# A change to a kernel

A Trainium2 kernel in raw Bass for eight cores. Each change is traced through the code before it is run; then its result is given, and at the end why.

## The inputs

From the reference program:

~~~python
kernel_name = 'mk_seq_postln_d1_jaxref_r4_d6ad85'
_drawn_inputs = setup_inputs
def setup_inputs(seed: int=0):
    np.random.seed(seed)
    _w = jnp.asarray
    def _L0_attn_setup():
        import jax, jax.numpy as jnp
        import numpy as np
        B, S, D = (8, 512, 256)
        key = jax.random.key(seed)
        kx, kw, kb = jax.random.split(key, 3)
        x = jax.random.normal(kx, (B, S, D), dtype=jnp.float32)
        W = jax.random.normal(kw, (3 * D, D), dtype=jnp.float32) * (1.0 / np.sqrt(D))
        b = jax.random.normal(kb, (3 * D,), dtype=jnp.float32) * 0.01
        return {'x': x, 'W': W, 'b': b}
    _L0_attn_in = _L0_attn_setup()
    def _L0_ffn_setup():
        import jax, jax.numpy as jnp
        import numpy as np
        EMB = 256
        FF = 4 * EMB
        def _ternary(w):
            scale = jnp.maximum(jnp.mean(jnp.abs(w)), 1e-08)
            w_t = jnp.clip(jnp.round(w / scale), -1.0, 1.0)
            return w + jax.lax.stop_gradient(w_t - w)
        key = jax.random.key(seed)
        kx, k1, k2, kb1, kb2 = jax.random.split(key, 5)
        x = jax.random.normal(kx, (4, 512, EMB), dtype=jnp.float32)
        lim1 = 1.0 / np.sqrt(EMB)
        lim2 = 1.0 / np.sqrt(FF)
        W1 = jax.random.uniform(k1, (FF, EMB), jnp.float32, -lim1, lim1)
        b1 = jax.random.uniform(kb1, (FF,), jnp.float32, -lim1, lim1)
        W2 = jax.random.uniform(k2, (EMB, FF), jnp.float32, -lim2, lim2)
        b2 = jax.random.uniform(kb2, (EMB,), jnp.float32, -lim2, lim2)
        return {'x': x, 'W1': W1, 'b1': b1, 'W2': W2, 'b2': b2}
    _L0_ffn_in = _L0_ffn_setup()
    _d = {'L0_attn_x': _L0_attn_in['x'], 'L0_attn_W': _L0_attn_in['W'], 'L0_attn_b': _L0_attn_in['b'], 'L0_ffn_W1': _L0_ffn_in['W1'], 'L0_ffn_b1': _L0_ffn_in['b1'], 'L0_ffn_W2': _L0_ffn_in['W2'], 'L0_ffn_b2': _L0_ffn_in['b2']}
    _x0 = _d['L0_attn_x']
    _d['L0_attn_x'] = jax.random.normal(jax.random.fold_in(jax.random.key(seed), 1), (8, 1024, 256), dtype=_x0.dtype)
    del _x0
    return _d
def setup_inputs(seed=0):
    import zlib
    import numpy as np
    out = dict(_drawn_inputs(seed))
    spreads = {}
    factors = {'L0_attn_b': 4.936, 'L0_ffn_b1': 23.028, 'L0_ffn_b2': 64.0}
    for name, (base, spread) in spreads.items():
        noise = np.random.default_rng([zlib.crc32(name.encode()), seed]).standard_normal(out[name].shape)
        drawn = base * np.exp(spread * noise) if base else spread * noise
        out[name] = jnp.asarray(drawn.astype(out[name].dtype))
    for name, factor in factors.items():
        out[name] = (out[name] * factor).astype(out[name].dtype)
    return out
~~~

## The kernel

This version passes the check below.

~~~python
from contextlib import ExitStack
import concourse.bass as bass
from concourse import mybir
ALU = mybir.AluOpType
ACT = mybir.ActivationFunctionType
F32 = mybir.dt.float32
F32R = mybir.dt.float32r
AX_X = mybir.AxisListType.X
CORES = 8
P = 128
HALF = 512
LN_EPS = 1e-5
MIN_SCALE = 1e-8
W1, W2 = 0, 1
def postln_block_kernel(nc, x, x_t, w_qk, w_v, cols, rows, w1_t, w2_t, out):
    S, D = x.shape
    DC = D // P
    TILES = S // P
    NH = S // HALF
    TPH = HALF // P
    FF = w1_t.shape[2]
    FC = FF // P
    U = NH * FC
    DV = D + 2
    SCALE = 1.0 / D
    L = 2 * TILES
    assert D & (D - 1) == 0 and NH == 2 and DC == 2 and TILES == 8 and FC == 8
    PIECES = [(0, HALF // 2), (HALF // 2, HALF), (HALF, S)]
    def pieces_for(last_column):
        return len([a for a, _ in PIECES if a < last_column])
    with ExitStack() as ctx:
        def sb(name, shape, dt=F32):
            return ctx.enter_context(nc.sbuf_tensor(name, shape, dt))
        def sem(name):
            return ctx.enter_context(nc.semaphore(name))
        ones = sb("ones", [P, P])
        neg_half, eps, zero = sb("neg_half", [P, 1]), sb("eps", [P, 1]), sb("zero", [P, 1])
        gelu_of_zero = sb("gelu_of_zero", [P, 1])
        column = sb("column", [P, FC + P])
        b1_col, identity = column[:, 0:FC], column[:, FC:]
        b2_row = sb("b2_row", [P, D])
        bqk = sb("bqk", [P, DC])
        g_bias, v_bias = sb("g_bias", [P, DC]), sb("v_bias", [P, DV])
        m_hi, m_lo = sb("m_hi", [P, DC, D], F32R), sb("m_lo", [P, DC, D], F32R)
        wv_hi, wv_lo = sb("wv_hi", [P, DC, DV], F32R), sb("wv_lo", [P, DC, DV], F32R)
        w1 = sb("w1", [P, DC, FF], F32R)
        w2 = sb("w2", [P, FC, D], F32R)
        tern = [w1[:].rearrange("p a b -> p (a b)"), w2[:].rearrange("p a b -> p (a b)")]
        PARTS = 4
        PART = D * FF // P // PARTS
        abs_part, part_sum = sb("abs_part", [P, 2, PARTS]), sb("part_sum", [P, 2, 2])
        scale, cut = sb("scale", [P, 2]), sb("cut", [P, 2])
        CONSTS = 6
        xt_hi, xt_lo = sb("xt_hi", [P, DC, S], F32R), sb("xt_lo", [P, DC, S], F32R)
        g_hi, g_lo = sb("g_hi", [P, DC, S], F32R), sb("g_lo", [P, DC, S], F32R)
        v_scaled, v_hl = sb("v_scaled", [P, D]), sb("v_hl", [P, TILES, 2, D], F32R)
        p_f = sb("p_f", [P, 2, S])
        p_hi, p_lo = sb("p_hi", [P, TILES, S], F32R), sb("p_lo", [P, TILES, S], F32R)
        x1 = sb("x1", [P, TILES, D])
        s_max, s_bias = sb("s_max", [P, TILES]), sb("s_bias", [P, TILES])
        p_sum, p_rsum = sb("p_sum", [P, TILES]), sb("p_rsum", [P, TILES])
        stats, mean_var = sb("stats", [P, L, 6]), sb("mean_var", [P, L, 2])
        var_eps, neg_mean = sb("var_eps", [P, L]), sb("neg_mean", [P, L])
        rstd, shift = sb("rstd", [P, L]), sb("shift", [P, L])
        xt_raw = p_f[:].rearrange("p h (c n) -> p h c n", c=DC)
        h_f = p_f[:].rearrange("p a (c n) -> p (a c) n", n=HALF)
        RH = 4
        with ExitStack() as early:
            def sb_early(name, shape):
                return early.enter_context(nc.sbuf_tensor(name, shape, F32))
            abs_w = sb_early("abs_w", [P, 2, D * FF // P])
            wqk = sb_early("wqk", [P, DC, 2 * D + 2])
            wv_raw = sb_early("wv_raw", [P, DC, D])
            tern_raw = sb_early("tern_raw", [P, 2, D * FF // P])
            v_f = sb_early("v_f", [P, TILES, DV])
        wq, bq_bk, wk = wqk[:, :, 0:D], wqk[:, :, D:D + 2], wqk[:, :, D + 2:]
        wq_b = wqk[:, :, 0:D + 2]
        x1t_hi, x1t_lo = sb("x1t_hi", [P, NH, DC, HALF], F32R), sb("x1t_lo", [P, NH, DC, HALF], F32R)
        h0_hi, h0_lo = sb("h0_hi", [P, FC, HALF], F32R), sb("h0_lo", [P, FC, HALF], F32R)
        def second_half_in(p_part):
            return p_part[:].rearrange("p a (b n) -> p (a b) n", n=HALF)[:, 0:FC, :]
        h_hi, h_lo = [h0_hi[:], second_half_in(p_hi)], [h0_lo[:], second_half_in(p_lo)]
        psum = ctx.enter_context(nc.psum_tensor("psum", [P, 8, HALF], F32))
        SCORE_PAIRS = 3
        def ps_scores(j):
            return psum[:, 2 * (j % SCORE_PAIRS):2 * (j % SCORE_PAIRS) + 2, :]
        ps_m = psum[:, 0:DC, 0:D + 2]
        ps_bias = psum[:, 2, 0:2 * DC].rearrange("p (c z) -> p c z", z=2)
        ps_g = [psum[:, bank, :] for bank in (4, 5, 7, 6)]
        ps_v = [psum[:, bank, 0:DV] for bank in (6, 7, 2, 7, 6, 7, 6, 7)]
        ps_sums = psum[:, 6, 0:2]
        ACC = [7, 4, 6, 5, 7, 4, 6, 7, 4, 6, 7, 4, 6, 7, 4, 6]
        ps_acc = [psum[:, bank, :] for bank in ACC]
        def used_before(k):
            return max([n + 1 for n in range(k) if ACC[n] == ACC[k]])
        ps_t = psum[:, 2:2 + DC, :]
        UP = [0, 1, 5]
        ps_h = [psum[:, UP[u % len(UP)], :] for u in range(U)]
        wqk_loaded = [sem(f"wqk_loaded{f}") for f in range(DC)]
        wv_loaded, bv_loaded, b2_loaded, cols_loaded = sem("wv_loaded"), sem("bv_loaded"), sem("b2_loaded"), sem("cols_loaded")
        xt_loaded = [sem(f"xt_loaded{n}") for n in range(len(PIECES))]
        tern_loaded = [sem("w1_loaded"), sem("w2_loaded")]
        x_loaded = [sem(f"x_loaded{h}") for h in range(NH)]
        out_stored = sem("out_stored")
        const_set, bqk_set, dot_set = sem("const_set"), sem("bqk_set"), sem("dot_set")
        m_psum, bias_psum = sem("m_psum"), sem("bias_psum")
        m_hi_act, m_hi_dve, m_lo_set = sem("m_hi_act"), sem("m_hi_dve"), sem("m_lo_set")
        wv_hi_set, wv_lo_set, wb_hi_set, wb_lo_set, bias_set = sem("wv_hi_set"), sem("wv_lo_set"), sem("wb_hi_set"), sem("wb_lo_set"), sem("bias_set")
        sign_set, abs_set, abs_summed, abs_psum = sem("sign_set"), sem("abs_set"), sem("abs_summed"), sem("abs_psum")
        scale_set, cut_set, tern_set = sem("scale_set"), sem("cut_set"), sem("tern_set")
        xt_hi_set, xt_lo_set = sem("xt_hi_set"), sem("xt_lo_set")
        g_psum, g_hi_set, g_lo_set = sem("g_psum"), sem("g_hi_set"), sem("g_lo_set")
        v_psum, v_taken, v_scaled_set = sem("v_psum"), sem("v_taken"), sem("v_scaled_set")
        v_hi_set, v_lo_set = sem("v_hi_set"), sem("v_lo_set")
        s_psum, max_set, bias_ready = sem("s_psum"), sem("max_set"), sem("bias_ready")
        exp_done, rsum_set = sem("exp_done"), sem("rsum_set")
        p_hi_set, p_lo_set = sem("p_hi_set"), sem("p_lo_set")
        acc_psum, low_added, acc_free = sem("acc_psum"), sem("low_added"), sem("acc_free")
        stats_set, mv_set = sem("stats_set"), sem("mv_set")
        eps_set, rstd_set, shift_set = sem("eps_set"), sem("rstd_set"), sem("shift_set")
        normed_act, normed_dve = sem("normed_act"), sem("normed_dve")
        b2_added = sem("b2_added")
        t_psum, t_hi_set, t_lo_set = sem("t_psum"), sem("t_hi_set"), sem("t_lo_set")
        h_psum, gelu_done = sem("h_psum"), sem("gelu_done")
        h_hi_act, h_hi_dve, h_lo_set = sem("h_hi_act"), sem("h_hi_dve"), sem("h_lo_set")
        x_view = x.rearrange("(p i) d -> p i d", p=P)
        out_view = out.rearrange("(p i) d -> p i d", p=P)
        def norms_by_act(count):
            return len([k for k in range(count) if k not in NORM_BY_DVE])
        def wait_normed(engine, count):
            engine.wait_ge(normed_act, norms_by_act(count))
            engine.wait_ge(normed_dve, count - norms_by_act(count))
        block = ctx.enter_context(nc.Block())
        @block.sync
        def _(sp):
            for f in range(DC):
                sp.dma_start(wqk[:, f, :], w_qk[:, f, :]).then_inc(wqk_loaded[f], 16)
            for n, (a, b) in enumerate(PIECES):
                half, first = a // HALF, a % HALF
                some = slice(first, first + b - a)
                sp.dma_start(xt_raw[:, half, :, some], x_t[half, :, :, some]).then_inc(xt_loaded[n], 16)
                if n == 1:
                    sp.dma_start(wv_raw[:], w_v).then_inc(wv_loaded, 16)
            sp.dma_start(v_bias[:, 0:D], rows[:, 0:D].broadcast_to([P, D])).then_inc(bv_loaded, 16)
            sp.dma_start(tern_raw[:, W1, :], w1_t.rearrange("p a b -> p (a b)")).then_inc(tern_loaded[W1], 16)
            sp.dma_start(tern_raw[:, W2, :], w2_t.rearrange("p a b -> p (a b)")).then_inc(tern_loaded[W2], 16)
            for h in range(NH):
                tiles = slice(h * TPH, (h + 1) * TPH)
                sp.dma_start(x1[:, tiles, :], x_view[:, tiles, :]).then_inc(x_loaded[h], 16)
            sp.dma_start(column[:], cols).then_inc(cols_loaded, 16)
            sp.dma_start(b2_row[:], rows[:, D:].broadcast_to([P, D])).then_inc(b2_loaded, 16)
            stores = 0
            for tiles in STORES:
                wait_normed(sp, TILES + tiles.stop)
                sp.dma_start(out_view[:, tiles, :], x1[:, tiles, :]).then_inc(out_stored, 16)
                stores += 1
            sp.wait_ge(out_stored, 16 * stores)
        @block.tensor
        def _(pe):
            def products(dst, terms, start=True, stop=True):
                for n, (lhs, rhs) in enumerate(terms):
                    last = nc.tensor.matmul(dst, lhs, rhs, start=start and n == 0,
                                            stop=stop and n == len(terms) - 1)
                return last
            def split_terms(l_hi, l_lo, r_hi, r_lo):
                return [(l_lo, r_hi), (l_hi, r_lo), (l_hi, r_hi)]
            def setup():
                pe.wait_ge(const_set, 1)
                for n in range(WARM_UP):
                    products(psum[:, 7, 0:P], [(ones[:], ones[:])])
                for f in range(DC):
                    pe.wait_ge(wqk_loaded[f], 16)
                    for c in range(DC):
                        last = nc.tensor.matmul(ps_m[:, c, :], wk[:, f, c * P:(c + 1) * P], wq_b[:, f, :],
                                                start=f == 0, stop=f == DC - 1)
                last.then_inc(m_psum, 1)
                for c in range(DC):
                    last = products(ps_bias[:, c, :], [(wq[:, f, c * P:(c + 1) * P], bq_bk[:, f, :])
                                                       for f in range(DC)])
                last.then_inc(bias_psum, 1)
            def values(j):
                rows_j = slice(j * P, (j + 1) * P)
                pe.wait_ge(xt_lo_set, pieces_for((j + 1) * P))
                if j == 0:
                    pe.wait_ge(wv_lo_set, 1)
                    pe.wait_ge(wb_lo_set, 1)
                elif j == 2:
                    pe.wait_ge(bias_set, 1)
                elif j == 3:
                    pe.wait_ge(v_taken, 2)
                elif j == TPH:
                    pe.wait_ge(scale_set, W1 + 1)
                elif j > TPH:
                    pe.wait_ge(g_lo_set, min(DC + j - TPH, NH * DC))
                    if j == TILES - 1:
                        pe.wait_ge(v_taken, j - 1)
                products(ps_v[j], [t for k in range(DC) for t in split_terms(
                    xt_hi[:, k, rows_j], xt_lo[:, k, rows_j], wv_hi[:, k, :], wv_lo[:, k, :])]).then_inc(v_psum, 1)
            def g_unit(u):
                half, c = u // DC, u % DC
                pe.wait_ge(xt_lo_set, pieces_for((half + 1) * HALF))
                if half:
                    pe.wait_ge(v_taken, TPH + c)
                columns = slice(half * HALF, (half + 1) * HALF)
                m_c = slice(c * P, (c + 1) * P)
                for k in range(DC):
                    if u == 0:
                        pe.wait_ge([m_hi_act, m_hi_dve][k], 1)
                    products(ps_g[u], [(m_hi[:, k, m_c], part[:, k, columns]) for part in (xt_lo, xt_hi)],
                             start=k == 0, stop=False)
                for k in range(DC):
                    if u == 0:
                        pe.wait_ge(m_lo_set, k + 1)
                    last = nc.tensor.matmul(ps_g[u], m_lo[:, k, m_c], xt_hi[:, k, columns], start=False,
                                            stop=k == DC - 1)
                last.then_inc(g_psum, 1)
            def scores(j):
                rows_j = slice(j * P, (j + 1) * P)
                if j % TPH == 0:
                    pe.wait_ge(g_lo_set, DC * (j // TPH + 1))
                if j == 0:
                    pe.wait_ge(xt_lo_set, len(PIECES))
                if j == 1:
                    pe.wait_ge(v_taken, 3)
                if j >= SCORE_PAIRS:
                    pe.wait_ge(exp_done, j - SCORE_PAIRS + 1)
                for half in range(NH):
                    columns = slice(half * HALF, (half + 1) * HALF)
                    last = products(ps_scores(j)[:, half, :], [t for k in range(DC) for t in split_terms(
                        g_hi[:, k, rows_j], g_lo[:, k, rows_j], xt_hi[:, k, columns], xt_lo[:, k, columns])])
                last.then_inc(s_psum, 1)
            def totals(n):
                if n == W1:
                    pe.wait_ge(bqk_set, 2)
                pe.wait_ge(abs_summed, n + 1)
                pe.wait_ge(v_taken, [1, 7][n])
                products(ps_sums, [(ones[:], part_sum[:, n, :])]).then_inc(abs_psum, 1)
            def mix_part(i, js):
                rows_i = slice(i * P, (i + 1) * P)
                if 0 in js:
                    if i == 0:
                        pe.wait_ge(v_taken, TILES)
                    elif i == 2:
                        pe.wait_ge(scale_set, W2 + 1)
                    elif i < 4:
                        pe.wait_ge(exp_done, TILES - SCORE_PAIRS + 1)
                    else:
                        pe.wait_ge(acc_free, used_before(i))
                for j in js:
                    if i == 0:
                        pe.wait_ge(p_lo_set, j + 1)
                        pe.wait_ge(v_lo_set, j + 1)
                    high = (ps_acc[i], p_hi[:, j, rows_i], v_hl[:, j, :, :])
                    low = (ps_acc[i][:, 0:D], p_lo[:, j, rows_i], v_hl[:, j, 0, :])
                    if j == 0:
                        nc.tensor.matmul(*high, start=True, stop=False)
                        nc.tensor.matmul(*low, start=False, stop=False)
                    else:
                        nc.tensor.matmul(*low, start=False, stop=False)
                        last = nc.tensor.matmul(*high, start=False, stop=j == TILES - 1)
                if TILES - 1 in js:
                    last.then_inc(acc_psum, 1)
            def mix(i):
                mix_part(i, range(TILES))
            def first_mixes():
                for js in (range(TILES - 3), [TILES - 3], [TILES - 2], [TILES - 1]):
                    for i in range(FIRST):
                        mix_part(i, js)
            def transpose_half(half):
                wait_normed(pe, TPH * (half + 1))
                if half:
                    pe.wait_ge(t_lo_set, DC)
                else:
                    pe.wait_ge(cols_loaded, 16)
                    pe.wait_ge(exp_done, TILES)
                for c in range(DC):
                    for i in range(TPH):
                        last = nc.tensor.transpose(ps_t[:, c, i * P:(i + 1) * P],
                                                   x1[:, half * TPH + i, c * P:(c + 1) * P], identity[:])
                    last.then_inc(t_psum, 1)
            def up(u):
                half, f = u // FC, u % FC
                if f == 0:
                    pe.wait_ge(t_lo_set, DC * (half + 1))
                if u == 0:
                    pe.wait_ge(tern_set, 2 * PARTS)
                if u == 2:
                    pe.wait_ge(acc_free, 4)
                if u >= len(UP):
                    pe.wait_ge(gelu_done, u - len(UP) + 1)
                products(ps_h[u], [(w1[:, k, f * P:(f + 1) * P], part[:, half, k, :])
                                   for part in (x1t_lo, x1t_hi) for k in range(DC)]).then_inc(h_psum, 1)
            def down_part(t, fs):
                half, tokens = t // TPH, slice((t % TPH) * P, (t % TPH + 1) * P)
                k = TILES + t
                if 0 in fs:
                    pe.wait_ge(acc_free, used_before(k))
                for f in fs:
                    if t % TPH == 0:
                        pe.wait_ge(h_lo_set, half * FC + f + 1)
                    last = products(ps_acc[k][:, 0:D], [(h_lo[half][:, f, tokens], w2[:, f, :]),
                                                        (h_hi[half][:, f, tokens], w2[:, f, :])],
                                    start=f == 0, stop=f == FC - 1)
                if FC - 1 in fs:
                    last.then_inc(acc_psum, 1)
            def down(t):
                down_part(t, range(FC))
            def ups(units):
                for u in units:
                    up(u)
            setup()
            g_unit(0); g_unit(1)
            values(0); values(1); values(2)
            scores(0); values(3)
            totals(W1); scores(1)
            values(4); g_unit(2); scores(2)
            g_unit(3); values(5); scores(3)
            scores(4)
            values(6); scores(5)
            values(7); scores(6)
            totals(W2); scores(7)
            first_mixes()
            for i in range(FIRST, 5):
                mix(i)
            mix_part(5, range(5)); transpose_half(0); mix_part(5, range(5, TILES))
            mix(6); ups([0]); mix(7); ups([1, 2, 3, 4, 5])
            transpose_half(1)
            ups([6, 7]); down_part(0, range(5))
            ups([8, 9, 10]); down_part(0, range(5, FC))
            down(1)
            ups([11, 12]); down(2)
            ups([13, 14, 15]); down(3)
            for t in range(TPH, TILES):
                down(t)
        @block.scalar
        def _(act):
            def xt_high(n):
                a, b = PIECES[n]
                act.wait_ge(xt_loaded[n], 16)
                nc.scalar.activation(xt_hi[:, :, a:b], xt_raw[:, a // HALF, :, a % HALF:a % HALF + b - a],
                                     ACT.Copy).then_inc(xt_hi_set, 1)
            def setup():
                xt_high(0)
                xt_high(1)
                act.wait_ge(wv_loaded, 16)
                nc.scalar.activation(wv_hi[:, :, 0:D], wv_raw[:], ACT.Copy).then_inc(wv_hi_set, 1)
                act.wait_ge(m_psum, 1)
                nc.scalar.activation(m_hi[:, 0, :], ps_m[:, 0, 0:D], ACT.Copy, scale=SCALE).then_inc(m_hi_act, 1)
                xt_high(2)
            def sign(n):
                act.wait_ge(tern_loaded[n], 16)
                nc.scalar.activation(tern[n], tern_raw[:, n, :], ACT.Sign).then_inc(sign_set, 1)
            def sums(n, parts):
                act.wait_ge(tern_loaded[n], 16)
                for k in parts:
                    some = slice(k * PART, (k + 1) * PART)
                    nc.scalar.activation(abs_w[:, n, some], tern_raw[:, n, some], ACT.Abs,
                                         accum_out=abs_part[:, n, k:k + 1]).then_inc(abs_set, 1)
            def g_high(u):
                half, c = u // DC, u % DC
                act.wait_ge(bias_set, 1)
                act.wait_ge(g_psum, u + 1)
                nc.scalar.activation(g_hi[:, c, half * HALF:(half + 1) * HALF], ps_g[u], ACT.Identity,
                                     bias=g_bias[:, c:c + 1]).then_inc(g_hi_set, 1)
            def exponentials(j):
                if j >= 2:
                    act.wait_ge(p_lo_set, j - 1)
                act.wait_ge(bias_ready, j + 1)
                nc.scalar.activation(p_f[:, j % 2, :], ps_scores(j), ACT.Exp, bias=s_bias[:, j:j + 1],
                                     accum_out=p_sum[:, j:j + 1]).then_inc(exp_done, 1)
            def p_high(j):
                act.wait_ge(exp_done, j + 1)
                nc.scalar.activation(p_hi[:, j, :], p_f[:, j % 2, :], ACT.Copy).then_inc(p_hi_set, 1)
            def v_high(j):
                act.wait_ge(rsum_set, j + 1)
                nc.scalar.activation(v_hl[:, j, 0, :], v_f[:, j, 0:D], ACT.Copy,
                                     scale=p_rsum[:, j:j + 1]).then_inc(v_hi_set, 1)
            def normalise(k):
                i = k % TILES
                act.wait_ge(shift_set, norms_by_act(k + 1))
                nc.scalar.activation(x1[:, i, :], x1[:, i, :], ACT.Identity, bias=shift[:, k:k + 1],
                                     scale=rstd[:, k:k + 1]).then_inc(normed_act, 1)
            def t_high(half):
                act.wait_ge(tern_set, 2 * PARTS)
                for c in range(DC):
                    act.wait_ge(t_psum, DC * half + c + 1)
                    nc.scalar.activation(x1t_hi[:, half, c, :], ps_t[:, c, :], ACT.Copy).then_inc(t_hi_set, 1)
            def gelu(u):
                act.wait_ge(h_psum, u + 1)
                if u >= RH:
                    act.wait_ge(h_lo_set, u - RH + 1)
                if u == 0:
                    act.wait_ge(p_lo_set, TILES)
                nc.scalar.activation(h_f[:, u % RH, :], ps_h[u], ACT.Gelu,
                                     bias=b1_col[:, u % FC:u % FC + 1]).then_inc(gelu_done, 1)
            def h_high(u):
                act.wait_ge(gelu_done, u + 1)
                act.wait_ge(acc_psum, TILES if u >= FC else 1)
                nc.scalar.activation(h_hi[u // FC][:, u % FC, :], h_f[:, u % RH, :], ACT.Copy).then_inc(h_hi_act, 1)
            def load_gelu():
                act.wait_ge(const_set, CONSTS)
                nc.scalar.activation(gelu_of_zero[:], zero[:], ACT.Gelu)
            def gelus(units):
                for u in units:
                    gelu(u)
                    if u - 1 in H_HIGH_ACT and u != units[0]:
                        h_high(u - 1)
                if units[-1] in H_HIGH_ACT:
                    h_high(units[-1])
            setup()
            g_high(0)
            g_high(1)
            sums(W1, range(PARTS))
            sign(W1)
            for j in range(TILES):
                exponentials(j)
                if j == 1:
                    g_high(DC)
                if j:
                    v_high(j - 1)
                p_high(j)
                if j == 0:
                    sign(W2)
                elif j <= PARTS:
                    sums(W2, [j - 1])
                if j == 1:
                    g_high(DC + 1)
            v_high(TILES - 1)
            load_gelu()
            for k in range(3):
                normalise(k)
            t_high(0)
            normalise(4)
            normalise(5)
            gelus([0])
            normalise(6)
            gelus([1, 2, 3, 4])
            t_high(1)
            gelus([5, 6, 7])
            gelus([8, 9, 10])
            normalise(8)
            gelus([11, 12])
            normalise(9)
            gelus([13, 14, 15])
            normalise(10)
            normalise(11)
        @block.vector
        def _(dve):
            def xt_low(n):
                a, b = PIECES[n]
                dve.wait_ge(xt_hi_set, n + 1)
                nc.vector.tensor_tensor(xt_lo[:, :, a:b], xt_raw[:, a // HALF, :, a % HALF:a % HALF + b - a],
                                        xt_hi[:, :, a:b].bitcast(F32), ALU.subtract).then_inc(xt_lo_set, 1)
            def setup():
                nc.vector.memset(ones[:], 1.0).then_inc(const_set, 1)
                nc.vector.memset(neg_half[:], -0.5).then_inc(const_set, 1)
                nc.vector.memset(eps[:], LN_EPS).then_inc(const_set, 1)
                nc.vector.memset(zero[:], 0.0).then_inc(const_set, 1)
                nc.vector.memset(part_sum[:], 0.0).then_inc(const_set, 1)
                nc.vector.memset(v_bias[:, D:DV], 0.0).then_inc(const_set, 1)
                for f in range(DC):
                    dve.wait_ge(wqk_loaded[f], 16)
                nc.vector.tensor_tensor(bqk[:], bq_bk[:, :, 0], bq_bk[:, :, 1], ALU.mult).then_inc(bqk_set, 1)
                dve.wait_ge(const_set, CONSTS)
                dve.wait_ge(bqk_set, 1)
                nc.vector.tensor_reduce(part_sum[:, W1, 1:2], bqk[:], AX_X, ALU.add).then_inc(bqk_set, 1)
                xt_low(0)
                xt_low(1)
                dve.wait_ge(m_psum, 1)
                nc.vector.tensor_scalar(m_hi[:, 1, :], ps_m[:, 1, 0:D], SCALE, None, ALU.mult).then_inc(m_hi_dve, 1)
                dve.wait_ge(m_hi_act, 1)
                dve.wait_ge(m_hi_dve, 1)
                for k in range(DC):
                    nc.vector.scalar_tensor_tensor(m_lo[:, k, :], ps_m[:, k, 0:D], SCALE, m_hi[:, k, :].bitcast(F32),
                                                   ALU.mult, ALU.subtract).then_inc(m_lo_set, 1)
                nc.vector.tensor_scalar(wv_hi[:, :, D:DV], ps_m[:, :, D:D + 2], SCALE, None, ALU.mult).then_inc(wb_hi_set, 1)
                dve.wait_ge(wb_hi_set, 1)
                nc.vector.scalar_tensor_tensor(wv_lo[:, :, D:DV], ps_m[:, :, D:D + 2], SCALE,
                                               wv_hi[:, :, D:DV].bitcast(F32), ALU.mult, ALU.subtract).then_inc(wb_lo_set, 1)
                dve.wait_ge(bias_psum, 1)
                nc.vector.tensor_scalar(g_bias[:], ps_bias[:, :, 1], SCALE, None, ALU.mult).then_inc(bias_set, 1)
                dve.wait_ge(wv_hi_set, 1)
                nc.vector.tensor_tensor(wv_lo[:, :, 0:D], wv_raw[:], wv_hi[:, :, 0:D].bitcast(F32),
                                        ALU.subtract).then_inc(wv_lo_set, 1)
            def dot_bias():
                dve.wait_ge(abs_psum, W1 + 1)
                nc.vector.tensor_scalar(v_bias[:, D:D + 1], ps_sums[:, 1:2], SCALE, None, ALU.mult).then_inc(dot_set, 1)
                dve.wait_ge(dot_set, 1)
                dve.wait_ge(v_taken, 3)
                nc.vector.tensor_scalar(v_f[:, 0:3, D], v_f[:, 0:3, D], v_bias[:, D:D + 1], None,
                                        ALU.add).then_inc(dot_set, 1)
            def take_values(j):
                if j == 0:
                    dve.wait_ge(bv_loaded, 16)
                    dve.wait_ge(const_set, CONSTS)
                dve.wait_ge(v_psum, j + 1)
                nc.vector.tensor_tensor(v_f[:, j, :], ps_v[j], v_bias[:], ALU.add).then_inc(v_taken, 1)
            def g_low(u):
                half, c = u // DC, u % DC
                columns = slice(half * HALF, (half + 1) * HALF)
                dve.wait_ge(g_hi_set, u + 1)
                nc.vector.scalar_tensor_tensor(g_lo[:, c, columns], ps_g[u], g_bias[:, c:c + 1],
                                               g_hi[:, c, columns].bitcast(F32), ALU.add, ALU.subtract).then_inc(g_lo_set, 1)
            def abs_sums(n):
                dve.wait_ge(abs_set, PARTS * (n + 1))
                nc.vector.tensor_reduce(part_sum[:, n, 0:1], abs_part[:, n, :], AX_X, ALU.add).then_inc(abs_summed, 1)
            def thresholds(n):
                dve.wait_ge(abs_psum, n + 1)
                nc.vector.tensor_scalar(scale[:, n:n + 1], ps_sums[:, 0:1], 1.0 / (D * FF), MIN_SCALE,
                                        ALU.mult, ALU.max).then_inc(scale_set, 1)
                dve.wait_ge(scale_set, n + 1)
                nc.vector.tensor_scalar(cut[:, n:n + 1], scale[:, n:n + 1], 0.5, None, ALU.mult).then_inc(cut_set, 1)
            def ternary(n, part):
                dve.wait_ge(cut_set, n + 1)
                dve.wait_ge(sign_set, n + 1)
                some = slice(part * PART, (part + 1) * PART)
                nc.vector.scalar_tensor_tensor(tern[n][:, some], abs_w[:, n, some], cut[:, n:n + 1],
                                               tern[n][:, some].bitcast(F32), ALU.is_gt, ALU.mult).then_inc(tern_set, 1)
            def row_max(j):
                dve.wait_ge(s_psum, j + 1)
                nc.vector.tensor_reduce(s_max[:, j:j + 1], ps_scores(j).rearrange("p a n -> p (a n)"),
                                        AX_X, ALU.max, negate=True).then_inc(max_set, 1)
            def exp_bias(j):
                t = v_f[:, j, D:D + 1]
                if j == 0:
                    dve.wait_ge(dot_set, 2)
                dve.wait_ge(v_taken, j + 1)
                dve.wait_ge(max_set, j + 1)
                nc.vector.scalar_tensor_tensor(s_bias[:, j:j + 1], s_max[:, j:j + 1], t, t,
                                               ALU.subtract, ALU.add).then_inc(bias_ready, 1)
            def softmax_sums(j):
                dve.wait_ge(exp_done, j + 1)
                nc.vector.reciprocal(p_rsum[:, j:j + 1], p_sum[:, j:j + 1]).then_inc(rsum_set, 1)
            def p_low(j):
                dve.wait_ge(p_hi_set, j + 1)
                nc.vector.tensor_tensor(p_lo[:, j, :], p_f[:, j % 2, :], p_hi[:, j, :].bitcast(F32),
                                        ALU.subtract).then_inc(p_lo_set, 1)
            def add_low(k):
                i = k % TILES
                if i % TPH == 0:
                    dve.wait_ge(x_loaded[i // TPH], 16)
                dve.wait_ge(acc_psum, k + 1)
                nc.vector.tensor_tensor(x1[:, i, :], ps_acc[k][:, D:], x1[:, i, :], ALU.add).then_inc(low_added, 1)
            def add_rest(k):
                i = k % TILES
                if k < TILES:
                    dve.wait_ge(low_added, k + 1)
                else:
                    dve.wait_ge(b2_added, i + 1)
                    dve.wait_ge(acc_psum, k + 1)
                nc.vector.tensor_tensor(x1[:, i, :], ps_acc[k][:, 0:D], x1[:, i, :], ALU.add).then_inc(acc_free, 1)
            def norm_stats(k):
                dve.wait_ge(acc_free, k + 1)
                nc.vector.bn_stats(stats[:, k, :], x1[:, k % TILES, :]).then_inc(stats_set, 1)
            def mean_variance(k):
                dve.wait_ge(stats_set, k + 1)
                nc.vector.bn_aggr(mean_var[:, k, :], stats[:, k, :]).then_inc(mv_set, 1)
            def residuals(ks):
                for step in (add_low, add_rest, norm_stats, mean_variance):
                    for k in ks:
                        if step is not add_low or k < TILES:
                            step(k)
            def normalise(k):
                i = k % TILES
                dve.wait_ge(rstd_set, k + 1)
                nc.vector.tensor_scalar(x1[:, i, :], x1[:, i, :], mean_var[:, k, 0:1], rstd[:, k:k + 1],
                                        ALU.subtract, ALU.mult).then_inc(normed_dve, 1)
            def t_low(half):
                for c in range(DC):
                    dve.wait_ge(t_hi_set, DC * half + c + 1)
                    nc.vector.tensor_tensor(x1t_lo[:, half, c, :], ps_t[:, c, :], x1t_hi[:, half, c, :].bitcast(F32),
                                            ALU.subtract).then_inc(t_lo_set, 1)
            def h_high(u):
                dve.wait_ge(gelu_done, u + 1)
                dve.wait_ge(acc_psum, TILES if u >= FC else 1)
                nc.vector.tensor_copy(h_hi[u // FC][:, u % FC, :], h_f[:, u % RH, :]).then_inc(h_hi_dve, 1)
            def h_low(u):
                if u in H_HIGH_ACT:
                    dve.wait_ge(h_hi_act, len([n for n in H_HIGH_ACT if n <= u]))
                else:
                    dve.wait_ge(h_hi_dve, len([n for n in range(u + 1) if n not in H_HIGH_ACT]))
                nc.vector.tensor_tensor(h_lo[u // FC][:, u % FC, :], h_f[:, u % RH, :],
                                        h_hi[u // FC][:, u % FC, :].bitcast(F32), ALU.subtract).then_inc(h_lo_set, 1)
            def h_halves(units):
                for n, u in enumerate(units):
                    if u not in H_HIGH_ACT:
                        h_high(u)
                    if n:
                        h_low(u - 1)
                h_low(units[-1])
            setup()
            xt_low(2)
            g_low(0)
            g_low(1)
            take_values(0)
            take_values(1)
            take_values(2)
            abs_sums(W1)
            for j in range(TILES):
                row_max(j)
                if j:
                    softmax_sums(j - 1)
                else:
                    dot_bias()
                exp_bias(j)
                if j == 0:
                    take_values(3)
                    thresholds(W1)
                    ternary(W1, 0)
                if j == 5:
                    abs_sums(W2)
                if j:
                    p_low(j - 1)
                if j == 6:
                    thresholds(W2)
                if j == 1:
                    take_values(4)
                    ternary(W1, 1)
                    g_low(2)
                if j == 2:
                    g_low(3)
                    take_values(5)
                    ternary(W1, 2)
                if j in (4, 5):
                    take_values(j + 2)
            softmax_sums(TILES - 1)
            ternary(W1, 3)
            p_low(TILES - 1)
            ternary(W2, 0)
            ternary(W2, 1)
            ternary(W2, 2)
            residuals([0, 1])
            residuals([2])
            residuals([3])
            ternary(W2, 3)
            normalise(3)
            residuals([4])
            t_low(0)
            residuals([5])
            residuals([6])
            h_halves([0])
            residuals([7])
            h_halves([1])
            normalise(7)
            h_halves([2, 3, 4])
            t_low(1)
            h_halves([5, 6, 7])
            h_halves([8])
            residuals([8])
            h_halves([9, 10])
            residuals([9])
            h_halves([11, 12])
            residuals([10])
            h_halves([13, 14, 15])
            for k in range(11, L):
                residuals([k])
                if k - 1 in NORM_BY_DVE:
                    normalise(k - 1)
            normalise(L - 1)
        @block.gpsimd
        def _(pool):
            def v_low(j):
                pool.wait_ge(rsum_set, j + 1)
                if j:
                    pool.wait_ge(v_lo_set, j)
                nc.gpsimd.tensor_tensor(v_scaled[:], v_f[:, j, 0:D], p_rsum[:, j:j + 1].broadcast_to([P, D]),
                                        ALU.mult).then_inc(v_scaled_set, 1)
                pool.wait_ge(v_hi_set, j + 1)
                pool.wait_ge(v_scaled_set, j + 1)
                nc.gpsimd.tensor_tensor(v_hl[:, j, 1, :], v_scaled[:], v_hl[:, j, 0, :].bitcast(F32),
                                        ALU.subtract).then_inc(v_lo_set, 1)
            def norm_factors(k):
                with_shift = k not in NORM_BY_DVE
                pool.wait_ge(mv_set, k + 1)
                nc.gpsimd.tensor_tensor(var_eps[:, k:k + 1], mean_var[:, k, 1:2], eps[:], ALU.add).then_inc(eps_set, 1)
                if with_shift:
                    nc.gpsimd.tensor_tensor(neg_mean[:, k:k + 1], zero[:], mean_var[:, k, 0:1], ALU.subtract)
                pool.wait_ge(eps_set, k + 1)
                nc.gpsimd.tensor_tensor(rstd[:, k:k + 1], var_eps[:, k:k + 1], neg_half[:], ALU.pow).then_inc(rstd_set, 1)
                if with_shift:
                    pool.wait_ge(rstd_set, k + 1)
                    nc.gpsimd.tensor_tensor(shift[:, k:k + 1], neg_mean[:, k:k + 1], rstd[:, k:k + 1],
                                            ALU.mult).then_inc(shift_set, 1)
            def add_b2(half):
                pool.wait_ge(t_psum, DC * (half + 1))
                if half == 0:
                    pool.wait_ge(b2_loaded, 16)
                for i in range(half * TPH, (half + 1) * TPH):
                    nc.gpsimd.tensor_tensor(x1[:, i, :], x1[:, i, :], b2_row[:], ALU.add).then_inc(b2_added, 1)
            pool.wait_ge(const_set, CONSTS)
            for j in range(TILES):
                v_low(j)
            for k in range(6):
                norm_factors(k)
            add_b2(0)
            for k in range(6, 8):
                norm_factors(k)
            add_b2(1)
            for k in range(8, L):
                norm_factors(k)
WARM_UP = 5
FIRST = 3
H_HIGH_ACT = [3, 5, 6, 7, 9, 11, 13, 15]
NORM_BY_DVE = [3, 7, 12, 13, 14, 15]
STORES = [slice(a, b) for a, b in ((0, 2), (2, 4), (4, 6), (6, 7), (7, 8))]
_INS = ["x", "x_t", "w_qk", "w_v", "cols", "rows", "w1_t", "w2_t"]
def kernel(L0_attn_x, L0_attn_W, L0_attn_b, L0_ffn_W1, L0_ffn_b1, L0_ffn_W2, L0_ffn_b2):
    import numpy as np
    import concourse.bacc as bacc
    from concourse import mybir as _mybir
    from concourse.bass_utils import run_bass_kernel_spmd as run
    x, W, b, W1_, b1, W2_, b2 = (np.asarray(a) for a in (
        L0_attn_x, L0_attn_W, L0_attn_b, L0_ffn_W1, L0_ffn_b1, L0_ffn_W2, L0_ffn_b2))
    B, S, D = x.shape
    FF = W1_.shape[0]
    DC, FC, TILES, NH = D // P, FF // P, S // P, S // HALF
    assert B == CORES
    def chunks(a, n):
        return a.reshape(n, P, -1).transpose(1, 0, 2)
    shared = {
        "w_qk": chunks(np.concatenate([W[:D], b[:D, None], b[D:2 * D, None], W[D:2 * D]], axis=1), DC),
        "w_v": chunks(W[2 * D:].T, DC),
        "cols": np.concatenate([b1.reshape(FC, P).T, np.eye(P, dtype=x.dtype)], axis=1),
        "rows": np.concatenate([b[2 * D:], b2]).reshape(1, 2 * D),
        "w1_t": chunks(W1_.T, DC),
        "w2_t": chunks(W2_.T, FC),
    }
    x_t = x.reshape(B, P, NH, TILES // NH, DC, P).transpose(0, 2, 5, 4, 3, 1).reshape(B, NH, P, DC, HALF)
    shared = {n: np.ascontiguousarray(a) for n, a in shared.items()}
    in_maps = [{f"in_{n}": a for n, a in {
        **shared, "x": np.ascontiguousarray(x[c]), "x_t": np.ascontiguousarray(x_t[c])}.items()} for c in range(CORES)]
    nc = bacc.Bacc("TRN2", target_bir_lowering=False, num_devices=CORES)
    args = [nc.dram_tensor(f"in_{n}", in_maps[0][f"in_{n}"].shape, _mybir.dt.from_np(in_maps[0][f"in_{n}"].dtype),
                           kind="ExternalInput").ap() for n in _INS]
    out = nc.dram_tensor("out_0", (S, D), _mybir.dt.from_np(x.dtype), kind="ExternalOutput").ap()
    postln_block_kernel(nc, *args, out)
    r = run(nc, in_maps, core_ids=list(range(CORES)))
    return np.stack([r.results[c]["out_0"] for c in range(CORES)])
~~~

## The check

Each version is built for the chip and then run in the instruction-level simulator with its race detector on. The run must end, and the outputs must be finite and agree with the reference within bounds. A version can fail by a data race, a semaphore race, a deadlock, NaN or inf, wrong values, a read of memory that it has not written, or a refusal by the build. The simulator fills memory that was never written with NaN and refuses most reads of bytes that still belong to an earlier tile.

## Change 1, to the kernel above

~~~diff
--- before.py
+++ after.py
@@ -34,7 +34,7 @@
         def sem(name):
             return ctx.enter_context(nc.semaphore(name))
         ones = sb("ones", [P, P])
-        neg_half, eps, zero = sb("neg_half", [P, 1]), sb("eps", [P, 1]), sb("zero", [P, 1])
+        neg_half, zero = sb("neg_half", [P, 1]), sb("zero", [P, 1])
         gelu_of_zero = sb("gelu_of_zero", [P, 1])
         column = sb("column", [P, FC + P])
         b1_col, identity = column[:, 0:FC], column[:, FC:]
@@ -50,7 +50,7 @@
         PART = D * FF // P // PARTS
         abs_part, part_sum = sb("abs_part", [P, 2, PARTS]), sb("part_sum", [P, 2, 2])
         scale, cut = sb("scale", [P, 2]), sb("cut", [P, 2])
-        CONSTS = 6
+        CONSTS = 7
         xt_hi, xt_lo = sb("xt_hi", [P, DC, S], F32R), sb("xt_lo", [P, DC, S], F32R)
         g_hi, g_lo = sb("g_hi", [P, DC, S], F32R), sb("g_lo", [P, DC, S], F32R)
         v_scaled, v_hl = sb("v_scaled", [P, D]), sb("v_hl", [P, TILES, 2, D], F32R)
@@ -59,8 +59,9 @@
         x1 = sb("x1", [P, TILES, D])
         s_max, s_bias = sb("s_max", [P, TILES]), sb("s_bias", [P, TILES])
         p_sum, p_rsum = sb("p_sum", [P, TILES]), sb("p_rsum", [P, TILES])
-        stats, mean_var = sb("stats", [P, L, 6]), sb("mean_var", [P, L, 2])
-        var_eps, neg_mean = sb("var_eps", [P, L]), sb("neg_mean", [P, L])
+        stats, mean_var = sb("stats", [P, L, 9]), sb("mean_var", [P, L, 2])
+        eps_tuple = stats[:, :, 6:9]
+        neg_mean = sb("neg_mean", [P, L])
         rstd, shift = sb("rstd", [P, L]), sb("shift", [P, L])
         xt_raw = p_f[:].rearrange("p h (c n) -> p h c n", c=DC)
         h_f = p_f[:].rearrange("p a (c n) -> p (a c) n", n=HALF)
@@ -111,13 +112,13 @@
         xt_hi_set, xt_lo_set = sem("xt_hi_set"), sem("xt_lo_set")
         g_psum, g_hi_set, g_lo_set = sem("g_psum"), sem("g_hi_set"), sem("g_lo_set")
         v_psum, v_taken, v_scaled_set = sem("v_psum"), sem("v_taken"), sem("v_scaled_set")
-        v_hi_set, v_lo_set = sem("v_hi_set"), sem("v_lo_set")
+        v_hi_set, v_lo_set, v_lo_last = sem("v_hi_set"), sem("v_lo_set"), sem("v_lo_last")
         s_psum, max_set, bias_ready = sem("s_psum"), sem("max_set"), sem("bias_ready")
         exp_done, rsum_set = sem("exp_done"), sem("rsum_set")
         p_hi_set, p_lo_set = sem("p_hi_set"), sem("p_lo_set")
         acc_psum, low_added, acc_free = sem("acc_psum"), sem("low_added"), sem("acc_free")
         stats_set, mv_set = sem("stats_set"), sem("mv_set")
-        eps_set, rstd_set, shift_set = sem("eps_set"), sem("rstd_set"), sem("shift_set")
+        rstd_set, shift_set = sem("rstd_set"), sem("shift_set")
         normed_act, normed_dve = sem("normed_act"), sem("normed_dve")
         b2_added = sem("b2_added")
         t_psum, t_hi_set, t_lo_set = sem("t_psum"), sem("t_hi_set"), sem("t_lo_set")
@@ -249,7 +250,10 @@
                 for j in js:
                     if i == 0:
                         pe.wait_ge(p_lo_set, j + 1)
-                        pe.wait_ge(v_lo_set, j + 1)
+                        if j == TILES - 1:
+                            pe.wait_ge(v_lo_last, 1)
+                        else:
+                            pe.wait_ge(v_lo_set, j + 1)
                     high = (ps_acc[i], p_hi[:, j, rows_i], v_hl[:, j, :, :])
                     low = (ps_acc[i][:, 0:D], p_lo[:, j, rows_i], v_hl[:, j, 0, :])
                     if j == 0:
@@ -454,7 +458,8 @@
             def setup():
                 nc.vector.memset(ones[:], 1.0).then_inc(const_set, 1)
                 nc.vector.memset(neg_half[:], -0.5).then_inc(const_set, 1)
-                nc.vector.memset(eps[:], LN_EPS).then_inc(const_set, 1)
+                nc.vector.memset(eps_tuple[:, :, 0:2], 0.0).then_inc(const_set, 1)
+                nc.vector.memset(eps_tuple[:, :, 2:3], D * LN_EPS).then_inc(const_set, 1)
                 nc.vector.memset(zero[:], 0.0).then_inc(const_set, 1)
                 nc.vector.memset(part_sum[:], 0.0).then_inc(const_set, 1)
                 nc.vector.memset(v_bias[:, D:DV], 0.0).then_inc(const_set, 1)
@@ -535,6 +540,11 @@
                 dve.wait_ge(p_hi_set, j + 1)
                 nc.vector.tensor_tensor(p_lo[:, j, :], p_f[:, j % 2, :], p_hi[:, j, :].bitcast(F32),
                                         ALU.subtract).then_inc(p_lo_set, 1)
+            def v_low(j):
+                dve.wait_ge(rsum_set, j + 1)
+                dve.wait_ge(v_hi_set, j + 1)
+                nc.vector.scalar_tensor_tensor(v_hl[:, j, 1, :], v_f[:, j, 0:D], p_rsum[:, j:j + 1],
+                                               v_hl[:, j, 0, :].bitcast(F32), ALU.mult, ALU.subtract).then_inc(v_lo_last, 1)
             def add_low(k):
                 i = k % TILES
                 if i % TPH == 0:
@@ -551,7 +561,7 @@
                 nc.vector.tensor_tensor(x1[:, i, :], ps_acc[k][:, 0:D], x1[:, i, :], ALU.add).then_inc(acc_free, 1)
             def norm_stats(k):
                 dve.wait_ge(acc_free, k + 1)
-                nc.vector.bn_stats(stats[:, k, :], x1[:, k % TILES, :]).then_inc(stats_set, 1)
+                nc.vector.bn_stats(stats[:, k, 0:6], x1[:, k % TILES, :]).then_inc(stats_set, 1)
             def mean_variance(k):
                 dve.wait_ge(stats_set, k + 1)
                 nc.vector.bn_aggr(mean_var[:, k, :], stats[:, k, :]).then_inc(mv_set, 1)
@@ -626,6 +636,7 @@
             softmax_sums(TILES - 1)
             ternary(W1, 3)
             p_low(TILES - 1)
+            v_low(TILES - 1)
             ternary(W2, 0)
             ternary(W2, 1)
             ternary(W2, 2)
@@ -672,12 +683,9 @@
             def norm_factors(k):
                 with_shift = k not in NORM_BY_DVE
                 pool.wait_ge(mv_set, k + 1)
-                nc.gpsimd.tensor_tensor(var_eps[:, k:k + 1], mean_var[:, k, 1:2], eps[:], ALU.add).then_inc(eps_set, 1)
+                nc.gpsimd.tensor_tensor(rstd[:, k:k + 1], mean_var[:, k, 1:2], neg_half[:], ALU.pow).then_inc(rstd_set, 1)
                 if with_shift:
                     nc.gpsimd.tensor_tensor(neg_mean[:, k:k + 1], zero[:], mean_var[:, k, 0:1], ALU.subtract)
-                pool.wait_ge(eps_set, k + 1)
-                nc.gpsimd.tensor_tensor(rstd[:, k:k + 1], var_eps[:, k:k + 1], neg_half[:], ALU.pow).then_inc(rstd_set, 1)
-                if with_shift:
                     pool.wait_ge(rstd_set, k + 1)
                     nc.gpsimd.tensor_tensor(shift[:, k:k + 1], neg_mean[:, k:k + 1], rstd[:, k:k + 1],
                                             ALU.mult).then_inc(shift_set, 1)
@@ -688,7 +696,7 @@
                 for i in range(half * TPH, (half + 1) * TPH):
                     nc.gpsimd.tensor_tensor(x1[:, i, :], x1[:, i, :], b2_row[:], ALU.add).then_inc(b2_added, 1)
             pool.wait_ge(const_set, CONSTS)
-            for j in range(TILES):
+            for j in range(TILES - 1):
                 v_low(j)
             for k in range(6):
                 norm_factors(k)
~~~

### Trace

1. The diff, in order.
 - `eps` is dropped, and `CONSTS` goes from 6 to 7.
 - `stats` grows to [P,16,9], with the view `eps_tuple = stats[:, :, 6:9]`. `var_eps` is dropped.
 - Semaphore `v_lo_last` is added and `eps_set` removed.
 - PE's first mix waits on `v_lo_last` for j=7.
 - Two memsets write the eps tuple.
 - DVE gains `v_low`, called once with j=7.
 - `bn_stats` writes columns 0:6, and `bn_aggr` reads all 9.
 - Pool's `norm_factors` issues `rstd` first, then `neg_mean`, then `shift`.
 - Pool's `v_low` loop runs j=0..6.

2. Constants. The increments on `const_set` are ones, neg_half, tuple 0:2, tuple 2:3, zero, part_sum and v_bias, which makes seven. All come from DVE. Every full wait uses `CONSTS`. PE waits only for 1, and `ones` is still the first memset. The count holds. No use of `eps` or `var_eps` is left: the new norm_factors names neither, and `eps_set` has neither a waiter nor an incrementer.

3. Is the tuple written before `bn_aggr` reads it? DVE itself executes `dve.wait_ge(const_set, CONSTS)` in setup, long before `mean_variance(0)`. `bn_stats(stats[:, k, 0:6], ...)` touches columns 0 to 5 only, so columns 6 to 8 survive for all k=0..15. `mean_variance(k)` waits `stats_set` at k+1. All nine values are written.

4. Does the arithmetic give variance plus eps? Two three-value tuples previously described 256 elements. If they hold count, mean and count times variance, the third tuple is (0, 0, 256·1e-5). The total count stays 256, the mean is unchanged, and the variance gains 0.00256/256 = 1e-5. Then `mean_var[:, k, 1:2]` to the power -0.5 is the right rstd. The Trainium skill does not give the tuple format. The code's choice of `D * LN_EPS` fits this form, and a zero count divides nothing when the divisor is the total count.

5. DVE's `v_low(7)`. It waits `rsum_set` at 8, met by `softmax_sums(7)` earlier on DVE. It waits `v_hi_set` at 8, met by ACT's `v_high(7)`, which needs `rsum_set` at 8 and follows `p_high(7)` on ACT. ACT's `exponentials(7)` needs `p_lo_set` at 6 and `bias_ready` at 8, both produced in or before DVE's loop trip 7. No cycle forms. The operands are SBUF [P,256] with a [P,1] scalar, all starting at partition 0, so the different-quadrant hazard is absent. `v_f` column 256 is not touched.

6. PE side. In `first_mixes` the tiles with i=0 go j=0..4, then 5, 6 and 7. For j=6 it waits `v_lo_set` at 7, and Pool increments it exactly seven times. For j=7 it waits `v_lo_last` at 1, which DVE increments once. Later rows i read the same `v_hl` after these waits on the same queue. Keeping a separate semaphore prevents DVE's increment from standing in for a Pool increment.

7. Memory reuse behind `v_f`. The early tensors are abs_w 16384 bytes, wqk 4112, wv_raw 2048, tern_raw 16384 and v_f 8256. Thus v_f spans roughly 38928 to 47184. In the reused area, h0_lo begins at 32768. Its first writer is DVE `h_low(0)`, after `h_high(0)` waited `acc_psum` at 1. That comes after PE's waits for `v_lo_set` 7 and `v_lo_last` 1, so Pool's seven reads and DVE's read are over. ACT's last read is covered through `v_hi_set` 8. This closes.

8. Space: stats grows by 16·3·4 = 192 bytes, while var_eps (64 bytes) and eps are freed. The growth is small.

9. Pool `norm_factors`, at k=0, with shift. Before the change the order was var_eps, neg_mean, wait eps_set, rstd with increment, wait rstd_set, shift. There `neg_mean` stood ahead of the `rstd` whose completion was awaited. Now the order is `rstd[:, 0:1]` with `.then_inc(rstd_set, 1)`, then `neg_mean[:, 0:1]` with no increment, then `pool.wait_ge(rstd_set, k + 1)`, then shift. Which wait covers the write of `neg_mean`? The wait for 1 is met by the instruction in front of `neg_mean`. It can pass while `neg_mean` is still running, and `shift` reads `neg_mean[:, k:k + 1]` next. No semaphore lies between them.

10. Does Pool's queue order suffice? The Trainium skill, on the GPSIMD engine, says that completion does not hold back the next Pool instruction. It demands a wait where a reader takes partitions that a different core wrote. Here both instructions use the same 128 partitions, so each core reads what it wrote itself, which softens the case on silicon. The page describes a core starting N+1 after its share of N, but it does not promise that a same-core read needs no completion wait for the race detector. The kernel otherwise awaits each Pool result it rereads: `v_scaled_set` before v_scaled is read, formerly `eps_set` before var_eps, and `rstd_set` before rstd. `neg_mean` alone has lost its cover. The same shape recurs for k=1, 2, 4, 5, 6, 8, 9, 10 and 11.

11. Other readers. ACT's `normalise` waits `shift_set`, and DVE's waits `rstd_set` at k+1 after its own `bn_aggr`. For k in NORM_BY_DVE, only rstd is produced, so nothing is exposed there.

12. Weighing. Counts, reuse, the moved v_low and the eps tuple hold up. The open place is `neg_mean` feeding `shift` on Pool with its only wait satisfied one instruction too early. It is met at k=0 on every schedule if same-engine reads are judged by completion. The alternative is a pass, should same-core order on Pool be accepted. The forecast leans narrowly to a data race on `neg_mean`.

Verdict before the run: it fails with a data race (chance of passing: 42 in 100).

### Result

The version failed with a data race.

~~~text
RaceCondition: Single-core race (core 0)
READ(neg_mean) without proper synchronization with prior op WRITE(neg_mean) which is Pool instruction #21, but this READ is only synchronized with Pool instructions through #20.
Prior Instruction I-1335 :  PL TensorTensor out=[dt.float32@neg_mean_set:[[16, 128], [1, 1]]] in=[dt.float32@zero_set:[[1, 128], [1, 1]], dt.float32@mean_var_set:[[32, 128], [1, 1]]] op=AluOpType.subtract 
Current Instruction I-1337 :  PL TensorTensor wait:S[rstd_set]>=1 out=[dt.float32@shift_set:[[16, 128], [1, 1]]] in=[dt.float32@neg_mean_set:[[16, 128], [1, 1]], dt.float32@rstd_set:[[16, 128], [1, 1]]] op=AluOpType.mult  update:S[shift_set]++1
~~~

## Trying a fix

Step 9 of the trace found this fault. The message's READ(neg_mean) is the `shift` product with `wait:S[rstd_set]>=1`, which covers Pool instructions through #20, the `rstd` power. The unsynchronized write is Pool instruction #21, the subtract into `neg_mean`. Issuing `neg_mean` ahead of `rstd` puts it under that wait.

~~~diff
--- before.py
+++ after.py
@@ -684,7 +684,8 @@
                 with_shift = k not in NORM_BY_DVE
                 pool.wait_ge(mv_set, k + 1)
+                if with_shift:
+                    nc.gpsimd.tensor_tensor(neg_mean[:, k:k + 1], zero[:], mean_var[:, k, 0:1], ALU.subtract)
                 nc.gpsimd.tensor_tensor(rstd[:, k:k + 1], mean_var[:, k, 1:2], neg_half[:], ALU.pow).then_inc(rstd_set, 1)
                 if with_shift:
-                    nc.gpsimd.tensor_tensor(neg_mean[:, k:k + 1], zero[:], mean_var[:, k, 0:1], ALU.subtract)
                     pool.wait_ge(rstd_set, k + 1)
                     nc.gpsimd.tensor_tensor(shift[:, k:k + 1], neg_mean[:, k:k + 1], rstd[:, k:k + 1],
~~~

With `neg_mean` issued before `rstd`, the wait on `rstd_set` at k + 1 covers both operands of `shift`, as in the passing kernel, for every k with a shift. No count changes and no semaphore is added. The remaining risk is a fault behind the race: the nine-column `bn_aggr` with its zero-count tuple gives variance plus eps only if the tuple format is as assumed, and the check stopped before comparing values. Chance of passing: 88 in 100.

The patched version passed the check.

The run confirms the reordering: the check reports no race, and the values stay within bounds with the nine-column `bn_aggr`. It was not run on a chip. The patch cures the fault with no new wait or semaphore. It gives up one part of the change, the issue of `rstd` ahead of `neg_mean` where a shift is made. The `NORM_BY_DVE` tiles keep their single `rstd` instruction, and the code shows no other place to mend.

## Why change 1 failed

The rule comes from the message: with no drain between them, a Pool read is ordered after an earlier Pool write only through the instruction whose completion was awaited, even when the write stands earlier in the same queue. In the passing kernel `neg_mean` also carried no increment, but it stood ahead of `rstd`, so the wait on `rstd` covered it.

The Trainium skill's GPSIMD page demands a wait only where a different core wrote the partitions, and here each core rereads its own. Harm on a chip is unclear and was not run.

The trace in hindsight. The forecast was right, by the right cause. Steps 9 and 10 decided it, and both hold.

Step 4 guessed the tuple format. The patched version keeps the same tuple and memsets and passes, so the tuple does not take the values out of bounds. The pass alone does not show that exactly 1e-5 is added to the variance. Step 10's open question, whether the detector judges Pool's own rereads by completion, is settled by the message: it does. The moved `v_low` and `v_lo_last` also stand unchanged in the patched version.

To carry over. When Pool instructions are reordered around a semaphore wait, check that each unsignalled write that is read after the wait still stands before the compute instruction whose increment is awaited, or has its own increment and wait, or an explicit drain between it and the read.
